# A change to a kernel

A Trainium2 kernel in raw Bass. Each change is traced through the code before it is run; then its result is given, and at the end why.

## The inputs

The reference program's inputs, by name, type and shape:

~~~text
L0_attn_x: float32 [2, 4096, 512]
L0_attn_Wq: float32 [512, 512]
L0_attn_Wk: float32 [512, 512]
L0_attn_Wv: float32 [512, 512]
L0_attn_Wa: float32 [512, 16]
L0_attn_ba: float32 [16]
L0_attn_Wb: float32 [512, 16]
L0_attn_bb: float32 [16]
L0_attn_Wg: float32 [512, 512]
L0_attn_Wo: float32 [512, 512]
L0_attn_g_norm: float32 [512]
L0_ffn_slot_init: float32 [64, 512]
L0_ffn_slot_scale: float32 [64, 1]
L0_ffn_w1: float32 [256, 1024]
L0_ffn_b1: float32 [256]
L0_ffn_w2: float32 [64, 256]
L0_ffn_b2: float32 [64]
L0_ffn_gru_wih: float32 [1536, 512]
L0_ffn_gru_whh: float32 [1536, 512]
L0_ffn_gru_bih: float32 [1536]
L0_ffn_gru_bhh: float32 [1536]
L0_ffn_wv: float32 [512, 512]
L0_ffn_bv: float32 [512]
L0_ffn_wo: float32 [512, 512]
L0_ffn_bo: float32 [512]
L0_ffn_tau: float32 [1]
~~~

## The kernel

This version passes the check below. Parts that the changes do not touch are left out, as marked.

~~~python
import numpy as np
import concourse.bass as bass
from concourse import mybir
from concourse.alu_op_type import AluOpType as ALU
from contextlib import ExitStack
f32 = mybir.dt.float32
i32 = mybir.dt.int32
ACT = mybir.ActivationFunctionType
AX = mybir.AxisListType
B, T, D = 2, 4096, 512
H, HD = 16, 32
NS, HID = 64, 256
P = 128
KC = D // P
NT = T // P
CH = 32
NC = P // CH
BIG = -3.0e38
def build(nc, x, Wq, Wk, Wv, Wa, ba, Wb, bb, Wg, Wo, g_norm, slot_init, slot_scale, w1, b1, w2, b2,
          wih, whh, bih, bhh, wv, bv, wo, bo, tau, out):
    ctx = ExitStack()
    with ctx:
        def sb(name, cols, dt=f32):
            return ctx.enter_context(nc.sbuf_tensor(name, [P, cols], dt))
        def sem(name):
            return ctx.enter_context(nc.semaphore(name))
        def sem2(name):
            return [sem(f"{name}{b}") for b in range(B)]
        x2_dram = nc.dram_tensor("x2_scratch", (B, NT, P, D), f32, kind="Internal").ap()
        at_dram = [nc.dram_tensor(f"alphaT_scratch{m}", (NT, P, P), f32, kind="Internal").ap() for m in range(2)]
        n_dram = nc.dram_tensor("n_scratch", (B, H, P, CH), f32, kind="Internal").ap()
        y_dram = nc.dram_tensor("y_scratch", (B, H, P, CH), f32, kind="Internal").ap()
        wih_dram = nc.dram_tensor("wihT_scratch", (P, 12 * D), f32, kind="Internal").ap()
        vo_dram = nc.dram_tensor("voT_scratch", (P, KC * D), f32, kind="Internal").ap()
# ... lines 35 to 37 left out
        w_ab = sb("w_ab", KC * 2 * H)
# ... lines 39 to 47 left out
        before = sb("before", P)
        upto = sb("upto", P)
        after = sb("after", P)
# ... lines 51 to 54 left out
        ab_bias = sb("ab_bias", 2 * H)
# ... lines 56 to 68 left out
        xnT = [sb(f"xnT{b}", D) for b in range(B)]
# ... lines 70 to 89 left out
        def heads(t, n=1):
            return t[:, 0:n * D].rearrange("p (h e) -> p h e", h=H)
        def bc(col):
            return col.unsqueeze(2).to_broadcast([P, H, HD])
        def allheads(mask):
            return mask.unsqueeze(1).to_broadcast([P, H, HD])
        SMALL = {}
        at = 0
# ... lines 98 to 104 left out
        def s(b, name):
            o, n = SMALL[name]
            return sm[b][:, o:o + n]
# ... lines 108 to 111 left out
        AB = [ctx.enter_context(nc.psum_tensor(f"AB{b}", [P, 1024], f32)) for b in range(B)]
        C = [ctx.enter_context(nc.psum_tensor(f"C{b}", [P, 512], f32)) for b in range(B)]
        ST = [ctx.enter_context(nc.psum_tensor(f"ST{b}", [P, 512], f32)) for b in range(B)]
        A = [AB[b][:, 0:512] for b in range(B)]
        Bk = [AB[b][:, 512:1024] for b in range(B)]
        ld = sem("ld")
        ring_in = [sem(f"ring_in{r}") for r in range(4)]
# ... lines 119 to 121 left out
        dve_own, pool_own, act_own = sem("dve_own"), sem("pool_own"), sem("act_own")
        xin_in, at_in, x2_st, at_st = sem2("xin_in"), sem("at_in"), sem2("x2_st"), sem("at_st")
        each = ("ffn_ps x1 bn xn xT_ps xnT k_ps v_ps ab_ps q_ps g_ps ssk kn v_ev qsq ssq q_ev "
                "zi gate e4 dec_ps draw d33 gram_ps s_ps scp y_ps yq "
                "y3 yT_ps yT x2 rbn rrs rxn rxT_ps rxnT h_ps hT lg_ps top ex al").split()
        shared = ("uw qg wo_ps ksq rs rk rq ez ln la be tanh rhsd cum_ps kd kqt kp qaT yv yrs ysq nn gq_ps "
                  "uw_ps kbd pt qe y1_ps xhold ghold rqh").split()
        S = {n: sem2(n) for n in each}
        S.update({n: [sem(n)] * B for n in shared})
        def both(i, b):
            return 2 * i - 1 + b
        sl_ps, sacc, aT_ps, aT = sem("sl_ps"), sem("sacc"), sem("aT_ps"), sem("aT")
        n_out, n_in, y_out, y_in = sem("n_out"), sem("n_in"), sem("y_out"), sem("y_in")
        eye_set, inv, wih_st, wih_in = sem("eye_set"), sem("inv"), sem("wih_st"), sem("wih_in")
# ... lines 136 to 138 left out
        def stand_alone(e):
            e.sem_inc(carriers, 1)
        class Own:
            def __init__(self, e, sm_):
                self.e, self.sem, self.base, self.n = e, sm_, 0, 0
            def __call__(self, ins):
                ins.then_inc(self.sem, 1)
                self.n += 1
                self.e.wait_ge(self.sem, self.base + self.n)
        jobs = []
        for j in range(2):
            jobs.append((w1[j * P:(j + 1) * P, 0:D], P, KC, ("w1", j)))
        jobs.append((w2, NS, 2, ("w2", 0)))
        for j in range(4):
            jobs.append((wo[j * P:(j + 1) * P, :], P, KC, ("wo", j)))
# ... lines 154 to 158 left out
        NJ = len(jobs)
        HSJ = [j for j in range(NJ) if jobs[j][3][0] == "hs"][0]
        rings = [kn[0], kn[1], qs[0], qs[1]]
        tps = [A[0], A[1], Bk[0], Bk[1]]
        woT = vk[0]
        hsT = gate[0]
        whh_ring = [gate[1], dr[0]]
        wih_region = [(kqT[0], 2), (kqT[1], 2), (qg[0], 2), (qg[1], 2), (bd[1], 4)]
        def wihT_at(k, j):
            n = 3 * k + j
            for buf, cols in wih_region:
                if n < cols:
                    return buf[:, n * D:(n + 1) * D]
                n -= cols
        def woT_at(k):
            return (vk[0], vk[1])[k // 2][:, (k % 2) * D:(k % 2 + 1) * D]
        def dest(j):
            kind, r = jobs[j][3]
            if kind == "w1":
                return w1T[:, :].rearrange("p (k n) -> p k n", k=KC)[:, :, r * P:(r + 1) * P]
            if kind == "w2":
                return w2T[:, :].rearrange("p (k n) -> p k n", k=2)
            if kind == "hs":
                return hsT[:, :].rearrange("p (k n) -> p k n", k=KC)
            if kind == "whh":
                return whh_ring[r % 2][:, :].rearrange("p (k n) -> p k n", k=KC)
            return None
        LD = 16 * 20
        b1c = ss[0]
        wvn = [pk[k // 2][:, (k % 2) * D:(k % 2 + 1) * D] for k in range(KC)]
        w1b = [nblk[:, 0:D], nblk[:, D:2 * D]]
        bhh_t, bih_t = (yblk, xnT[0]), (qa[1], xnT[1])
        bv_c, bo_t = ss[1], u[1]
        mean_t, prod_t = scr[0], scr[1]
        ssc = sm[0][:, 0:1]
        taut = sm[0][:, 1:2]
        def ring_user(j, n):
            seen = 0
            for jj in range(NJ):
                if jobs[jj][0] is not None:
                    if seen == n - 4:
                        return jj + 1
                    seen += 1
        def ring_no(j):
            return sum(1 for jj in range(j) if jobs[jj][0] is not None)
        def diagonal(b, c):
            return bd[b][CH * c:CH * (c + 1), :].rearrange("p (h m) -> p h m", h=H)[:, :, CH * c:CH * (c + 1)]
        def gh_part(pe, mm, r, j):
            pe.wait_ge(wt_ev, HSJ + 2 + r)
            if r >= 2:
                pe.wait_ge(gh_ev, r - 1)
            for k in range(KC):
                last = mm(C[r % 2][:, 0:P], hsT[:, k * P:(k + 1) * P], whh_ring[r % 2][:, k * P:(k + 1) * P],
                          start=(k == 0), stop=(k == KC - 1))
            last.then_inc(gh_ps, 1)
        giT, gr, gz, gn, ht, hTT = kn[0], qs[0], qs[1], gate[0], gate[1], kn[1]
        NMID = 4
        def mid(e, m):
            o_pe, o_act, o_dve = 4 * m, 5 * m, 7 * m
            if e is nc.tensor:
                mm, tr = nc.tensor.matmul, nc.tensor.transpose
                e.wait_ge(mid_dve, o_dve + 1)
                e.wait_ge(aT, NT * (m + 1))
                for k in range(KC):
                    last = tr(Bk[0][:, k * P:(k + 1) * P], ht[:, k * P:(k + 1) * P], ident[:, :])
                last.then_inc(mid_pe, 1)
                e.wait_ge(mid_act, o_act + 1)
                if m == 1:
                    e.wait_ge(wih_in, 16 * (len(wih_region) + 1))
                for j, dst in enumerate((A[0], A[1], C[0])):
                    for k in range(KC):
                        last = mm(dst[:, :], giT[:, k * P:(k + 1) * P], wihT_at(k, j),
                                  start=(k == 0), stop=(k == KC - 1))
                last.then_inc(mid_pe, 1)
                e.wait_ge(mid_dve, o_dve + 6)
                for k in range(KC):
                    last = tr(Bk[0][:, k * P:(k + 1) * P], ht[:, k * P:(k + 1) * P], ident[:, :])
                last.then_inc(mid_pe, 1)
                e.wait_ge(mid_act, o_act + 5)
                for k in range(KC):
                    last = mm(Bk[1][:, :], hTT[:, k * P:(k + 1) * P], voT[:, k * D:(k + 1) * D],
                              start=(k == 0), stop=(k == KC - 1))
                last.then_inc(mid_pe, 1)
                e.wait_ge(mid_dve, o_dve + 7)
            elif e is nc.scalar:
                act = nc.scalar.activation
                e.wait_ge(mid_pe, o_pe + 1)
                act(giT[:, :], Bk[0][:, :], ACT.Copy).then_inc(mid_act, 1)
                e.wait_ge(mid_dve, o_dve + 2)
                act(gr[:, :], gr[:, :], ACT.Sigmoid).then_inc(mid_act, 1)
                e.wait_ge(mid_dve, o_dve + 3)
                act(gz[:, :], gz[:, :], ACT.Sigmoid).then_inc(mid_act, 1)
                e.wait_ge(mid_dve, o_dve + 4)
                act(gn[:, :], gn[:, :], ACT.Tanh).then_inc(mid_act, 1)
                e.wait_ge(mid_pe, o_pe + 3)
                act(hTT[:, :], Bk[0][:, :], ACT.Copy).then_inc(mid_act, 1)
        @block.sync
        def _(sp):
            def load(dst, src):
                sp.dma_start(dst, src, allow_slow_non_contiguous=True).then_inc(ld, 16)
            load(hs[0:NS, :], slot_init)
            load(hs[NS:P, :], slot_init)
            load(ssc[0:NS, :], slot_scale)
            load(ssc[NS:P, :], slot_scale)
            load(taut, tau.partition_broadcast(P))
            load(b1c[:, 0:2], b1.rearrange("(j p) -> p j", p=P))
            load(b2s[:, :], b2.partition_broadcast(P))
            load(bv_c[:, 0:KC], bv.rearrange("(j p) -> p j", p=P))
            load(bo_t[:, :], bo.partition_broadcast(P))
            load(ab_bias[:, 0:H], ba.partition_broadcast(P))
            load(ab_bias[:, H:2 * H], bb.partition_broadcast(P))
            load(gcol[:, :], g_norm.rearrange("(j p) -> p j", p=P))
            load(bih_t[0][:, :], bih[0:2 * D].partition_broadcast(P))
# ... lines 272 to 290 left out
            for m, w in enumerate((Wk, Wv, Wq, Wg)):
                load(w4[:, :, m, :], w.rearrange("(k p) n -> p k n", p=P))
            wab = w_ab[:, :].rearrange("p (k m n) -> p k m n", k=KC, m=2)
            for m, w in enumerate((Wa, Wb)):
                load(wab[:, :, m, :], w.rearrange("(k p) n -> p k n", p=P))
            def load_x(src, n, i, free):
                for b in range(B):
                    if free is not None:
                        sp.wait_ge(free[b], i)
                    sp.dma_start(xin[b][:, :], src[b, bass.ds(n, 1), :, :].rearrange("o p d -> (o p) d"))\
                        .then_inc(xin_in[b], 16)
            def store_at(m, n, count):
                sp.wait_ge(aT, count)
                sp.dma_start(at_dram[m][bass.ds(n, 1), :, :].rearrange("o p d -> (o p) d"), aT_out[:, :])\
                    .then_inc(at_st, 16)
# ... lines 306 to 325 left out
            def load_at(m, n):
                sp.dma_start(aT_in[:, :], at_dram[m][bass.ds(n, 1), :, :].rearrange("o p d -> (o p) d"))\
                    .then_inc(at_in, 16)
            def prefetch(m):
                load_x(x_t, m, m, S["x1"])
                load_at(0, m)
# ... lines 332 to 385 left out
        def _(pe):
# ... lines 387 to 407 left out
            pe.wait_ge(gh_ev, 12)
            mm(C[0][:, :], aT_in[0:NS, :], hs[0:NS, :], start=True, stop=True).then_inc(set_pe, 1)
            for k in range(KC):
                if k >= 2:
# ... lines 412 to 419 left out
            def transpose_to(dst, src):
                for k in range(KC):
                    last = tr(dst[:, k * P:(k + 1) * P], src[:, k * P:(k + 1) * P], ident[:, :])
                return last
            def route_xT(j, n, dst, src, bs=range(B)):
                for b in bs:
                    pe.wait_ge(S["rxn"][b], n)
                    if j is not None:
                        pe.wait_ge(S["yT"][b], j)
                    transpose_to(dst[b], src[b]).then_inc(S["rxT_ps"][b], 1)
            def route_hidden(j, n, dst, bs=range(B)):
                for b in bs:
                    pe.wait_ge(S["rxnT"][b], n)
                    if j is not None:
                        pe.wait_ge(S["x2"][b], j)
                    for j2 in range(2):
                        for k in range(KC):
                            last = mm(dst[b][:, j2 * P:(j2 + 1) * P], w1T[:, k * HID + j2 * P:k * HID + (j2 + 1) * P],
                                      xnT[b][:, k * P:(k + 1) * P], start=(k == 0), stop=(k == KC - 1))
                    last.then_inc(S["h_ps"][b], 1)
            def route_logits(j, n):
                for b in range(B):
                    if j is None and b == 0:
                        pe.wait_ge(aT, n - 1)
                    pe.wait_ge(S["hT"][b], n)
                    for j2 in range(2):
                        last = mm(Bk[b][:, HID:HID + NS], hT[b][:, j2 * P:(j2 + 1) * P], w2T[:, j2 * NS:(j2 + 1) * NS],
                                  start=(j2 == 0), stop=(j2 == 1))
                    last.then_inc(S["lg_ps"][b], 1)
            def route_slots(j, n, src):
                if j is None:
                    pe.wait_ge(sacc, n - 1)
                for b in range(B):
                    pe.wait_ge(S["al"][b], n)
                    al = alpha[:, b * NS:(b + 1) * NS]
                    mm(A[0][b * NS:(b + 1) * NS, :], al, src[b][:, :], start=True, stop=True)
                    last = mm(A[1][b * NS:(b + 1) * NS, 0:1], al, ones[:, 0:1], start=True, stop=True)
                last.then_inc(sl_ps, 1)
                tr(Bk[0][:, 3 * P:4 * P], alpha[:, :], ident[:, :]).then_inc(aT_ps, 1)
            def pass1_pe(n, odd, more):
                route_logits(None, n)
                if more:
                    route_xT(None, n + 1, C, rx[1 - odd])
                    route_hidden(None, n + 1, ST)
                route_slots(None, n, rx[odd])
# ... lines 465 to 467 left out
            with pe.Fori(1, NT // 2) as i:
                pass1_pe(2 * i - 1, 1, True)
                pass1_pe(2 * i, 0, True)
            pass1_pe(NT - 1, 1, True)
            pass1_pe(NT, 0, False)
            mid(pe, 0)
            def h32(t, c, h, w, o, n):
                return t[CH * c:CH * (c + 1), h * w + o:h * w + o + n]
            def blocks(b, rhs):
                for h in range(H):
                    last = mm(AB[b][:, h * 2 * HD:(h + 1) * 2 * HD], bd[b][:, h * P:(h + 1) * P],
                              rhs[:, h * 2 * HD:(h + 1) * 2 * HD], start=True, stop=True)
                return last
            def project(b, m, dst):
                for k in range(KC):
                    last = mm(dst, xnT[b][:, k * P:(k + 1) * P], w_kvqg[:, (k * 4 + m) * D:(k * 4 + m + 1) * D],
                              start=(k == 0), stop=(k == KC - 1))
                return last
            def first_ffn(m, free, count):
                for b in range(B):
                    if free is not None:
                        pe.wait_ge(S[free][b], count)
                    pe.wait_ge(at_in, 16 * m)
                    mm(C[b][:, :], aT_in[b * NS:(b + 1) * NS, :], sv[b * NS:(b + 1) * NS, :], start=True, stop=True)\
                        .then_inc(S["ffn_ps"][b], 1)
            def first_xT(m):
                for b in range(B):
                    pe.wait_ge(S["xn"][b], m)
                    transpose_to(C[b], xn[b]).then_inc(S["xT_ps"][b], 1)
            def first_k(m):
                for b in range(B):
                    pe.wait_ge(S["xnT"][b], m)
                    project(b, 0, C[b][:, :]).then_inc(S["k_ps"][b], 1)
            def project_q(b, n):
                pe.wait_ge(S["kn"][b], n)
                project(b, 2, C[b][:, :]).then_inc(S["q_ps"][b], 1)
            def project_v(b, n):
                pe.wait_ge(S["q_ev"][b], n)
                project(b, 1, C[b][:, :]).then_inc(S["v_ps"][b], 1)
            def update(b, j):
                pe.wait_ge(S["scp"][b], NC * (j - 1) + 1)
                stand_alone(pe)
                for c in range(NC):
                    o = CH * ((c + 1) % NC)
                    for h in range(H):
                        mm(ST[b][o:o + CH, h * HD:(h + 1) * HD], h32(pk[b], c, h, 2 * HD, HD, HD),
                           h32(u[b], c, h, HD, 0, HD), start=(h == 0), stop=False, skip_group_check=True)
            def step_pe(n, j, m):
                if n is not None:
                    if j is not None:
                        pe.wait_ge(sacc, j + NT - 1)
                    for b in range(B):
                        for k in range(KC):
                            last = mm(A[b][:, 0:2 * H], xnT[b][:, k * P:(k + 1) * P], w_ab[:, k * 2 * H:(k + 1) * 2 * H],
                                      start=(k == 0), stop=(k == KC - 1))
                        last.then_inc(S["ab_ps"][b], 1)
                    project_q(0, n)
                    if j is not None:
                        pe.wait_ge(aT, j + NT - 1)
                    for b in range(B):
                        pe.wait_ge(S["la"][b], both(n, b))
                        for m2, mask in enumerate((before, upto, after, chunk)):
                            last = mm(A[b][:, 64 + m2 * H:64 + (m2 + 1) * H], mask[:, :], s(b, "la"), start=True, stop=True)
                        last.then_inc(S["cum_ps"][b], 1)
                    for b in range(B):
                        pe.wait_ge(S["rhsd"][b], both(n, b))
                        mm(Bk[b][:, :], after[:, :], dr[b][:, :], start=True, stop=True).then_inc(S["dec_ps"][b], 1)
                    project_q(1, n)
                if j is not None:
                    pe.wait_ge(aT, j + NT - 1)
                    pe.wait_ge(y_in, 16 * B * NC * j)
                    for b in range(B):
                        pe.wait_ge(S["kp"][b], both(j, b))
                        if n is not None:
                            pe.wait_ge(S["e4"][b], n)
                            pe.wait_ge(S["draw"][b], n)
                        else:
                            pe.wait_ge(sacc, j + NT - 1)
                        blocks(b, vk[b]).then_inc(S["uw_ps"][b], 1)
                if n is not None:
                    project_v(0, n)
                if j is not None:
                    for b in range(B):
                        pe.wait_ge(S["uw"][b], both(j, b))
                        pe.wait_ge(S["kd"][b], both(j, b))
                        blocks(b, pk[b]).then_inc(S["gq_ps"][b], 1)
                for b in range(B):
                    if n is not None:
                        pe.wait_ge(S["kbd"][b], both(n, b))
                        if j is not None:
                            pe.wait_ge(S["qg"][b], both(j, b))
                        else:
                            pe.wait_ge(S["e4"][b], n)
                            pe.wait_ge(S["draw"][b], n)
                        blocks(b, kqT[b]).then_inc(S["gram_ps"][b], 1)
                if j is not None:
                    update(0, j)
                    update(1, j)
                if n is not None:
                    project_v(1, n)
                for b in range(B):
                    if j is not None:
# ... lines 570 to 572 left out
                        for h in range(H):
                            for c in range(NC):
                                last = mm(h32(C[b], c, h, HD, 0, HD), h32(pk[b], c, h, 2 * HD, 0, CH),
                                          h32(u[b], c, h, HD, 0, HD), start=(h == 0), stop=False, skip_group_check=True)
                        last.then_inc(S["y1_ps"][b], 1)
                def project_g(first, last):
                    if n is None:
                        return
                    for q in range(first, last):
                        b, k = q // KC, q % KC
                        if k == 0:
                            pe.wait_ge(S["pt"][b], both(n, b))
                        ins = mm(Bk[b][:, :], xnT[b][:, k * P:(k + 1) * P], w_kvqg[:, (k * 4 + 3) * D:(k * 4 + 4) * D],
                                 start=(k == 0), stop=(k == KC - 1))
                        if k == KC - 1:
                            ins.then_inc(S["g_ps"][b], 1)
                G_UPTO = (0, 3, 6, 8, 8)
                for c in range(NC):
                    if j is not None:
                        for b in range(B):
# ... lines 593 to 597 left out
                            for h in range(H):
                                last = mm(ST[b][o:o + CH, h * HD:(h + 1) * HD], h32(qg[b], c, h, 2 * HD, HD, HD),
                                          h32(ss[b], c, h, HD, 0, HD), start=False, stop=True, skip_group_check=True)
                            last.then_inc(S["s_ps"][b], 1)
                            for h in range(H):
                                last = mm(h32(C[b], c, h, HD, 0, HD), h32(qg[b], c, h, 2 * HD, 0, CH),
                                          h32(ss[b], c, h, HD, 0, HD), start=False, stop=True, skip_group_check=True)
                            if c == NC - 1:
                                last.then_inc(S["y_ps"][b], 1)
# ... lines 607 to 612 left out
                if j is not None:
# ... lines 614 to 618 left out
                    for b in range(B):
# ... lines 620 to 622 left out
                        for k in range(KC):
                            last = mm(Bk[b][:, :], xnT[b][:, k * P:(k + 1) * P], w_out[:, k * D:(k + 1) * D],
                                      start=(k == 0), stop=(k == KC - 1))
                        last.then_inc(S["wo_ps"][b], 1)
# ... lines 627 to 645 left out
            with pe.Fori(NT + 1, 2 * NT + 1) as i:
                for b in range(B):
                    pe.wait_ge(at_in, 16 * i)
                    pe.wait_ge(S["x1"][b], i - 1)
                    mm(C[b][:, :], aT_in[b * NS:(b + 1) * NS, :], sv[b * NS:(b + 1) * NS, :], start=True, stop=True)\
                        .then_inc(S["ffn_ps"][b], 1)
        @block.scalar
        def _(sc):
            act = nc.scalar.activation
            own = Own(sc, act_own)
            for j in range(0, NJ):
# ... lines 657 to 661 left out
                if kind in ("wo", "wih"):
                    for k in range(KC):
                        to = woT_at(k)[:, r * P:(r + 1) * P] if kind == "wo" else wihT_at(k, r // 4)[:, r % 4 * P:(r % 4 + 1) * P]
                        last = act(to, view[:, k, :], ACT.Copy)
                    last.then_inc(wt_ev, 1)
                else:
                    act(dest(j), view, ACT.Copy).then_inc(wt_ev, 1)
            def move(dst, src, n, ps, done):
                sc.wait_ge(ps, n)
                act(dst, src, ACT.Copy).then_inc(done, 1)
            def route_move_x(n, src, bs=range(B)):
                for b in bs:
                    move(xnT[b][:, :], src[b][:, :], n, S["rxT_ps"][b], S["rxnT"][b])
            def route_gelu(n, src):
                for b in range(B):
                    sc.wait_ge(S["h_ps"][b], n)
                    for j in range(2):
                        last = act(hT[b][:, j * P:(j + 1) * P], src[b][:, j * P:(j + 1) * P], ACT.Gelu, bias=h_bias[:, j:j + 1])
                    last.then_inc(S["hT"][b], 1)
            def route_exp(n):
                for b in range(B):
                    sc.wait_ge(S["top"][b], n)
                    act(lgt[b][:, 2 * NS:3 * NS], lgt[b][:, 0:NS], ACT.Exp, bias=s(b, "negm")).then_inc(S["ex"][b], 1)
            def route_aT(n):
                sc.wait_ge(aT_ps, n)
                sc.wait_ge(at_st, 16 * (n - 1))
                act(aT_out[:, :], Bk[0][:, 3 * P:4 * P], ACT.Copy).then_inc(aT, 1)
            sc.wait_ge(ready, 1)
            route_move_x(1, C)
            route_gelu(1, ST)
            with sc.Fori(1, NT) as i:
                route_move_x(i + 1, C)
                route_exp(i)
                route_gelu(i + 1, ST)
                route_aT(i)
            route_exp(NT)
            route_aT(NT)
            mid(sc, 0)
            def move_first(m):
                for b in range(B):
                    move(xnT[b][:, :], C[b][:, :], m, S["xT_ps"][b], S["xnT"][b])
            def square_k(m):
                for b in range(B):
                    sc.wait_ge(S["k_ps"][b], m)
                    act(scr[b][:, :], C[b][:, :], ACT.Square).then_inc(S["ksq"][b], 1)
            def move_state(j, b, c):
                sc.wait_ge(S["s_ps"][b], NC * (j - 1) + c)
                act(ss[b][CH * c:CH * (c + 1), :], ST[b][CH * c:CH * (c + 1), :], ACT.Copy).then_inc(S["scp"][b], 1)
            def step_act(n, j, m):
                if j is not None:
                    for b in range(B):
                        move_state(j, b, 0)
                if n is not None:
                    for b in range(B):
                        sc.wait_ge(S["zi"][b], n)
                        act(s(b, "ez"), s(b, "zi"), ACT.Exp).then_inc(S["ez"][b], 1)
                    for b in range(B):
                        sc.wait_ge(S["ez"][b], both(n, b))
                        act(s(b, "ln"), s(b, "ez")[:, 0:H], ACT.Ln, bias=1.0).then_inc(S["ln"][b], 1)
                    def move_q(b):
                        sc.wait_ge(S["q_ps"][b], n)
                        act(qs[b][:, :], C[b][:, :], ACT.Copy)
                        sc.wait_ge(S["ssk"][b], n)
                        act(scr[b][:, :], C[b][:, :], ACT.Square).then_inc(S["q_ev"][b], 1)
                    move_q(0)
                    for b in range(B):
                        sc.wait_ge(S["cum_ps"][b], both(n, b))
                        act(s(b, "e4"), A[b][:, 64:64 + 4 * H], ACT.Exp).then_inc(S["e4"][b], 1)
                    for b in range(B):
                        sc.wait_ge(S["dec_ps"][b], n)
                        act(dr[b][:, :], Bk[b][:, :], ACT.Exp).then_inc(S["draw"][b], 1)
                    move_q(1)
                def move_v(b):
                    if n is None:
                        return
                    if j is not None:
                        sc.wait_ge(S["uw_ps"][b], both(j, b))
                    move(heads(vk[b], 2)[:, :, 0:HD], C[b][:, :].rearrange("p (h e) -> p h e", h=H), n,
                         S["v_ps"][b], S["v_ev"][b])
                if j is not None:
                    for b in range(B):
                        sc.wait_ge(S["uw_ps"][b], both(j, b))
                        for c in range(NC):
                            act(diagonal(b, c), heads(AB[b], 2)[CH * c:CH * (c + 1), :, HD:2 * HD], ACT.Copy)
                        act(heads(u[b]), heads(AB[b], 2)[:, :, 0:HD], ACT.Copy).then_inc(S["uw"][b], 1)
                move_v(0)
                if n is not None:
                    for b in range(B):
                        sc.wait_ge(S["kqt"][b], both(n, b))
                        if j is not None:
                            sc.wait_ge(S["gq_ps"][b], both(j, b))
                        for c in range(NC):
                            last = act(diagonal(b, c), heads(kqT[b], 2)[CH * c:CH * (c + 1), :, 0:HD], ACT.Copy)
                        last.then_inc(S["kbd"][b], 1)
                move_v(1)
                def tanh_g(b):
                    if n is not None:
                        sc.wait_ge(S["g_ps"][b], n)
                        sc.wait_ge(S["qe"][b], both(n, b))
                        act(scr[b][:, :], Bk[b][:, :], ACT.Tanh, scale=0.5).then_inc(S["tanh"][b], 1)
                for c in range(1, NC):
                    if j is not None:
                        for b in range(B):
                            move_state(j, b, c)
                    if c >= NC - B:
                        tanh_g(c - (NC - B))
                if j is not None:
                    for b in range(B):
                        sc.wait_ge(S["yq"][b], j)
                        act(u[b][:, :], kn[b][:, :], ACT.Square, accum_out=s(b, "ys")).then_inc(S["ysq"][b], 1)
                    for b in range(B):
                        move(xnT[b][:, :], A[b][:, :], j, S["yT_ps"][b], S["yT"][b])
                    for b in range(B):
                        sc.wait_ge(S["x2"][b], j)
                        sc.dma_start(x2_dram[b, bass.ds(j - 1, 1), :, :].rearrange("o p d -> (o p) d"), xh[b][:, :])\
                            .then_inc(x2_st[b], 16)
                        route_move_x(j + NT, A, (b,))
                    route_gelu(j + NT, Bk)
                if m is not None:
                    move_first(m)
# ... lines 782 to 797 left out
        def _(pl):
# ... lines 799 to 805 left out
            def power(dst, a, n):
                return g.tensor_tensor(dst, a, half[:, 0:n], ALU.pow)
            def rstd(b, n, bn, rs):
                pl.wait_ge(S[bn][b], n)
                stand_alone(pl)
                own(g.tensor_scalar(s(b, "vs"), s(b, "mv")[:, 1:2], 1e-5, None, ALU.add))
                power(s(b, "rstd"), s(b, "vs"), 1).then_inc(S[rs][b], 1)
            pl.wait_ge(ready, 1)
# ... lines 814 to 819 left out
            def hold(dst, src):
                return g.tensor_copy(dst, src)
            def step_pool(n, j, m):
                if n is not None:
                    for b in range(B):
                        pl.wait_ge(S["la"][b], both(n, b))
                        g.tensor_tensor(heads(dr[b]), bc(s(b, "la")), allheads(tri[:, :]), ALU.mult).then_inc(S["rhsd"][b], 1)
                    for b in range(B):
                        pl.wait_ge(S["ssq"][b], n)
# ... lines 829 to 841 left out
                    for b in range(B):
                        if j is not None:
                            pl.wait_ge(S["qg"][b], both(j, b))
                        pl.wait_ge(S["e4"][b], n)
                        g.tensor_tensor(heads(qa[b], 2)[:, :, HD:2 * HD], bc(s(b, "e4")[:, 3 * H:4 * H]),
                                        allheads(eye32[:, :]), ALU.mult).then_inc(S["qaT"][b], 1)
# ... lines 848 to 883 left out
            def over_k(m):
                for b in range(B):
                    pl.wait_ge(S["ssk"][b], m)
                    power(s(b, "rk"), s(b, "ssk"), H).then_inc(S["rk"][b], 1)
# ... lines 888 to 891 left out
            PER = 1 + 2 * 4
# ... lines 893 to 901 left out
        def _(ve):
# ... lines 903 to 963 left out
            def moments(b, src, bn):
                own(v.bn_stats(s(b, "stats"), src))
                stand_alone(ve)
                v.bn_aggr(s(b, "mv"), s(b, "stats")).then_inc(bn, 1)
            def route_moments(n, src, b):
                if src is xin:
                    ve.wait_ge(xin_in[b], 16 * n)
                else:
                    ve.wait_ge(S["x2"][b], n - NT)
                stand_alone(ve)
                moments(b, src[b][:, :], S["rbn"][b])
            def route_normalise(n, src, dst, b):
                ve.wait_ge(S["rrs"][b], n)
                ts(dst[b][:, :], src[b][:, :], s(b, "mv")[:, 0:1], s(b, "rstd"), ALU.subtract, ALU.mult)\
                    .then_inc(S["rxn"][b], 1)
            def route_top(n):
                for b in range(B):
                    lg, rep = lgt[b][:, 0:NS], lgt[b][:, NS:2 * NS]
                    ve.wait_ge(S["lg_ps"][b], n)
                    own(stt(lg, Bk[b][:, HID:HID + NS], itau[:, :], b2s[:, :], ALU.mult, ALU.add))
                    stand_alone(ve)
                    own(v.max(s(b, "top"), lg))
                    ts(s(b, "negm"), s(b, "top")[:, 0:1], -1.0, None, ALU.mult).then_inc(S["top"][b], 1)
                    stand_alone(ve)
                    own(v.match_replace(out=rep, in_to_replace=s(b, "top"), in_values=lg, imm_value=BIG))
                    own(tt(rep, lg, rep, ALU.not_equal))
            def route_weights(n):
                for b in range(B):
                    e, al = lgt[b][:, 2 * NS:3 * NS], alpha[:, b * NS:(b + 1) * NS]
                    ve.wait_ge(S["ex"][b], n)
                    own(tt(lgt[b][:, 0:NS], e, lgt[b][:, NS:2 * NS], ALU.mult))
                    own(v.tensor_reduce(s(b, "den"), lgt[b][:, 0:NS], AX.X, ALU.add))
                    own(v.reciprocal(s(b, "rden"), s(b, "den")))
                    ve.wait_ge(aT_ps, n - 1)
                    ts(al, lgt[b][:, 0:NS], s(b, "rden"), None, ALU.mult).then_inc(S["al"][b], 1)
            def route_sums(n):
                ve.wait_ge(sl_ps, n)
                tt(slotacc[:, 0:D], slotacc[:, 0:D], A[0][:, :], ALU.add)
                tt(slotacc[:, D:D + 1], slotacc[:, D:D + 1], A[1][:, 0:1], ALU.add).then_inc(sacc, 1)
            def pass1_dve(n, odd, more):
                route_top(n)
                if more:
                    for b in range(B):
                        route_moments(n + 2, xin, b)
                route_weights(n)
                route_sums(n)
                if more:
                    for b in range(B):
                        route_normalise(n + 2, xin, rx[odd], b)
            ROUTE = 2 * (1 + 1 + 1 + 1 + 1 + 3)
# ... lines 1014 to 1020 left out
            with ve.Fori(1, NT // 2) as i:
                own.base, own.n = base0 + 2 * ROUTE * (i - 1), 0
                pass1_dve(2 * i - 1, 1, True)
                pass1_dve(2 * i, 0, True)
                assert own.n == 2 * ROUTE
            own.base, own.n = 0, base0 + 2 * ROUTE * (NT // 2 - 1)
            pass1_dve(NT - 1, 1, False)
            pass1_dve(NT, 0, False)
            def mid_dve_part(m):
                o_pe, o_act = 4 * m, 5 * m
                ve.wait_ge(sacc, NT * (m + 1))
                own(ts(s(0, "den"), slotacc[:, D:D + 1], 1e-8, None, ALU.add))
                own(v.reciprocal(s(0, "rden"), s(0, "den")))
                own(ts(ht[:, :], slotacc[:, 0:D], s(0, "rden"), None, ALU.mult))
                own(v.memset(slotacc[:, :], 0.0))
                ve.nop().then_inc(mid_dve, 1)
                ve.wait_ge(mid_pe, o_pe + 2)
                tt(gr[:, :], A[0][:, :], gh[:, 0:D], ALU.add).then_inc(mid_dve, 1)
                tt(gz[:, :], A[1][:, :], gh[:, D:2 * D], ALU.add).then_inc(mid_dve, 1)
                own(tt(gn[:, :], C[0][:, :], bih_n[:, :], ALU.add))
                ve.wait_ge(mid_act, o_act + 2)
                own(tt(gr[:, :], gr[:, :], gh[:, 2 * D:3 * D], ALU.mult))
                tt(gn[:, :], gn[:, :], gr[:, :], ALU.add).then_inc(mid_dve, 1)
                ve.wait_ge(mid_act, o_act + 4)
                own(tt(gr[:, :], hs[:, :], gn[:, :], ALU.subtract))
                own(tt(gz[:, :], gz[:, :], gr[:, :], ALU.mult))
                own(tt(ht[:, :], gn[:, :], gz[:, :], ALU.add))
                ve.nop().then_inc(mid_dve, 2)
                ve.wait_ge(mid_pe, o_pe + 4)
                stt(sv[:, :], Bk[1][:, :], 0.5, bvo[:, :], ALU.mult, ALU.add).then_inc(mid_dve, 1)
            mid_dve_part(0)
            def first_x1(m, held):
                for b in range(B):
                    ve.wait_ge(S["ffn_ps"][b], m)
                    ve.wait_ge(xin_in[b], 16 * (m + NT))
                    if held:
                        ve.wait_ge(S["xhold"][b], both(m - 1, b))
                    tt(xc[b][:, :], xin[b][:, :], C[b][:, :], ALU.add).then_inc(S["x1"][b], 1)
                    ve.wait_ge(S["x1"][b], m)
                    moments(b, xc[b][:, :], S["bn"][b])
                for b in range(B):
                    ve.wait_ge(S["rs"][b], both(m, b))
                    ts(xn[b][:, :], xc[b][:, :], s(b, "mv")[:, 0:1], s(b, "rstd"), ALU.subtract, ALU.mult)\
                        .then_inc(S["xn"][b], 1)
            def invert(n, first, last):
                if n is None:
                    return
                if first == 0:
                    ve.wait_ge(eye_set, n)
                    ve.wait_ge(n_in, 16 * n)
                N = nblk[:, :].rearrange("p (s t) -> p s t", s=CH)
                Y = yblk[:, :].rearrange("p (r t) -> p r t", r=CH)
                for s_ in range(first, last):
                    rows, cols = s_ + 1, CH - 1 - s_
                    o = outer[:, 0:rows * cols].rearrange("p (r t) -> p r t", r=rows)
                    own(tt(o, Y[:, 0:rows, s_:s_ + 1].to_broadcast([P, rows, cols]),
                           N[:, s_:s_ + 1, s_ + 1:CH].to_broadcast([P, rows, cols]), ALU.mult))
                    ins = tt(Y[:, 0:rows, s_ + 1:CH], Y[:, 0:rows, s_ + 1:CH], o, ALU.subtract)
                    if s_ < CH - 2:
                        own(ins)
                    else:
                        ins.then_inc(inv, 1)
            def square_sums(m, b):
                ve.wait_ge(S["ksq"][b], both(m, b))
                own(v.tensor_reduce(s(b, "ssk"), heads(scr[b]), AX.X, ALU.add))
                ts(s(b, "ssk"), s(b, "ssk"), 1e-24, None, ALU.max).then_inc(S["ssk"][b], 1)
            def first_k(m):
                for b in range(B):
                    ve.wait_ge(S["rk"][b], both(m, b))
                    tt(heads(kn[b]), C[b][:, :].rearrange("p (h e) -> p h e", h=H), bc(s(b, "rk")), ALU.mult)\
                        .then_inc(S["kn"][b], 1)
                for b in range(B):
                    ve.wait_ge(S["kn"][b], m)
                    v.transpose(heads(kqT[b], 2)[:, :, 0:HD], heads(kn[b]))
            def step_dve(n, j, m):
                if n is not None:
                    for b in range(B):
                        ve.wait_ge(S["ab_ps"][b], n)
                        own(tt(s(b, "ab"), A[b][:, 0:2 * H], ab_bias[:, :], ALU.add))
                        za, zb = s(b, "ab")[:, 0:H], s(b, "ab")[:, H:2 * H]
                        stt(s(b, "zi")[:, 0:H], za, -1.0, za, ALU.mult, ALU.min)
                        ts(s(b, "zi")[:, H:2 * H], zb, -1.0, 80.0, ALU.mult, ALU.min).then_inc(S["zi"][b], 1)
                    for b in range(B):
                        ve.wait_ge(S["ln"][b], both(n, b))
                        stt(s(b, "la"), s(b, "ab")[:, 0:H], 0.0, s(b, "ln"), ALU.min, ALU.subtract).then_inc(S["la"][b], 1)
                        own(ts(s(b, "opb"), s(b, "ez")[:, H:2 * H], 1.0, None, ALU.add))
                        v.reciprocal(s(b, "be"), s(b, "opb")).then_inc(S["be"][b], 1)
                if n is not None:
                    for b in range(B):
                        ve.wait_ge(S["q_ev"][b], n)
                        own(v.tensor_reduce(s(b, "ssq"), heads(scr[b]), AX.X, ALU.add))
                        ts(s(b, "ssq"), s(b, "ssq"), 1e-24, None, ALU.max).then_inc(S["ssq"][b], 1)
                        v.transpose(heads(kqT[b], 2)[:, :, HD:2 * HD], heads(qs[b])).then_inc(S["kqt"][b], 1)
                if j is not None:
                    for b in range(B):
                        ve.wait_ge(S["gq_ps"][b], both(j, b))
                        ve.wait_ge(S["qaT"][b], both(j, b))
                        tt(qg[b][:, :], qa[b][:, :], AB[b][:, :], ALU.subtract).then_inc(S["qg"][b], 1)
                if n is not None:
                    for b in range(B):
                        ve.wait_ge(S["e4"][b], n)
                        if j is not None:
                            ve.wait_ge(S["uw_ps"][b], both(j, b))
                        tt(heads(vk[b], 2)[:, :, HD:2 * HD], heads(kn[b]), bc(s(b, "e4")[:, 0:H]), ALU.mult)\
                            .then_inc(S["kp"][b], 1)
                    for b in range(B):
                        if j is not None:
                            ve.wait_ge(S["qg"][b], both(j, b))
                        own(tt(heads(scr[b]), heads(qs[b]), bc(s(b, "e4")[:, H:2 * H]), ALU.mult))
                        v.transpose(heads(qa[b], 2)[:, :, 0:HD], heads(scr[b])).then_inc(S["qe"][b], 1)
                    for b in range(B):
                        ve.wait_ge(S["gram_ps"][b], n)
                        ve.wait_ge(S["d33"][b], n)
                        tt(heads(nn[b]), AB[b][:, :].rearrange("p (h e) -> p h e", h=H)[:, :, 0:HD],
                           D33[b][:, :, 0:HD], ALU.mult).then_inc(S["nn"][b], 1)
                invert(n, 0, 8)
                if n is not None:
                    for b in range(B):
# ... lines 1139 to 1143 left out
                for b in range(B):
                    if n is not None:
                        ve.wait_ge(S["tanh"][b], both(n, b))
                        if j is not None:
                            ve.wait_ge(S["ghold"][b], both(n - 1, b))
                        stt(gate[b][:, :], scr[b][:, :], 1.0, Bk[b][:, :], ALU.add, ALU.mult).then_inc(S["gate"][b], 1)
                    if b == 0:
                        invert(n, 15, 18)
                if j is not None:
# ... lines 1153 to 1159 left out
                    for b in range(B):
                        ve.wait_ge(S["ysq"][b], both(j, b))
                        ts(s(b, "yv"), s(b, "ys"), 1.0 / D, 1e-5, ALU.mult, ALU.add).then_inc(S["yv"][b], 1)
                    for b in range(B):
                        ve.wait_ge(S["yrs"][b], both(j, b))
# ... lines 1165 to 1167 left out
                if j is not None:
                    for b in range(B):
                        ve.wait_ge(S["wo_ps"][b], both(j, b))
                        ve.wait_ge(S["xhold"][b], both(j, b))
                        tt(xh[b][:, :], xh[b][:, :], Bk[b][:, :], ALU.add).then_inc(S["x2"][b], 1)
                        route_moments(j + NT, xh, b)
                        route_normalise(j + NT, xh, qs, b)
                if m is not None:
                    first_x1(m, True)
                if j is not None:
                    route_top(j + NT)
# ... lines 1179 to 1199 left out
            PER = ROUTE + 2 * 6 + 2 * (CH - 1) - 1
# ... lines 1201 to 1209 left out
            with ve.Fori(NT + 1, 2 * NT + 1) as i:
                for b in range(B):
                    ve.wait_ge(S["ffn_ps"][b], i)
                    ve.wait_ge(xin_in[b], 16 * (i + NT))
                    ve.wait_ge(x2_st[b], 16 * (i - 1))
                    tt(xc[b][:, :], xin[b][:, :], C[b][:, :], ALU.add).then_inc(S["x1"][b], 1)
_INS = ['L0_attn_x', 'L0_attn_Wq', 'L0_attn_Wk', 'L0_attn_Wv', 'L0_attn_Wa', 'L0_attn_ba', 'L0_attn_Wb', 'L0_attn_bb',
        'L0_attn_Wg', 'L0_attn_Wo', 'L0_attn_g_norm', 'L0_ffn_slot_init', 'L0_ffn_slot_scale', 'L0_ffn_w1', 'L0_ffn_b1',
        'L0_ffn_w2', 'L0_ffn_b2', 'L0_ffn_gru_wih', 'L0_ffn_gru_whh', 'L0_ffn_gru_bih', 'L0_ffn_gru_bhh', 'L0_ffn_wv',
        'L0_ffn_bv', 'L0_ffn_wo', 'L0_ffn_bo', 'L0_ffn_tau']
_OUTS = [((B, T, D), 'float32')]
def kernel(**inputs):
# ... lines 1222 to 1227 left out
    for name in _INS:
        a = _np.ascontiguousarray(inputs[name])
        arrays[f"in_{name}_dram"] = a
        args.append(nc.dram_tensor(f"in_{name}_dram", a.shape, _mybir.dt.from_np(a.dtype), kind="ExternalInput").ap())
    for i, (shape, dtype) in enumerate(_OUTS):
        dt = _mybir.dt.from_np(_np.dtype(dtype))
        args.append(nc.dram_tensor(f"out_{i}_dram", shape, dt, kind="ExternalOutput").ap())
# ... lines 1235 to 1239 left out
~~~

## The check

Each version is built for the chip and then run in the instruction-level simulator with its race detector on. The run must end, and the outputs must be finite and agree with the reference within bounds. A version can fail by a data race, a semaphore race, a deadlock, NaN or inf, wrong values, a read of memory that it has not written, or a refusal by the build. The simulator fills memory that was never written with NaN and refuses most reads of bytes that still belong to an earlier tile. The race detector takes semaphore waits and drains, with what follows from them, as order. Queue order serves between TensorE's matmuls and transposes, except in the row-tile case below; on another engine it does not order a compute instruction's write after an earlier compute instruction's read, whatever the distance. It also counts as data races, when nothing orders them, two engines on one PSUM bank and 32-partition quadrant, reads included; two matmuls from different row tiles of one tiling mode into one bank and quadrant; and two Pool instructions in which different Q7 cores both read or both write the same 16 partitions, the cores being counted from each operand's start partition. A wait on an engine's compute instruction covers its earlier compute instructions. Most reads of SBUF or PSUM bytes last written under another tensor's name are refused, padding included.

## Change 1, to the kernel above

~~~diff
--- before.py
+++ after.py
@@ -201,6 +201,9 @@
                     seen += 1
         def ring_no(j):
             return sum(1 for jj in range(j) if jobs[jj][0] is not None)
+        def ab_place(b):
+            at = HID + NS + b * 2 * H
+            return Bk[1][:, at:at + 2 * H]
         def diagonal(b, c):
             return bd[b][CH * c:CH * (c + 1), :].rearrange("p (h m) -> p h m", h=H)[:, :, CH * c:CH * (c + 1)]
         def gh_part(pe, mm, r, j):
@@ -514,20 +517,19 @@
                            h32(u[b], c, h, HD, 0, HD), start=(h == 0), stop=False, skip_group_check=True)
             def step_pe(n, j, m):
                 if n is not None:
-                    if j is not None:
-                        pe.wait_ge(sacc, j + NT - 1)
                     for b in range(B):
                         for k in range(KC):
-                            last = mm(A[b][:, 0:2 * H], xnT[b][:, k * P:(k + 1) * P], w_ab[:, k * 2 * H:(k + 1) * 2 * H],
+                            last = mm(ab_place(b), xnT[b][:, k * P:(k + 1) * P], w_ab[:, k * 2 * H:(k + 1) * 2 * H],
                                       start=(k == 0), stop=(k == KC - 1))
                         last.then_inc(S["ab_ps"][b], 1)
                     project_q(0, n)
                     if j is not None:
+                        pe.wait_ge(sacc, j + NT - 1)
                         pe.wait_ge(aT, j + NT - 1)
                     for b in range(B):
                         pe.wait_ge(S["la"][b], both(n, b))
                         for m2, mask in enumerate((before, upto, after, chunk)):
-                            last = mm(A[b][:, 64 + m2 * H:64 + (m2 + 1) * H], mask[:, :], s(b, "la"), start=True, stop=True)
+                            last = mm(A[b][:, m2 * H:(m2 + 1) * H], mask[:, :], s(b, "la"), start=True, stop=True)
                         last.then_inc(S["cum_ps"][b], 1)
                     for b in range(B):
                         pe.wait_ge(S["rhsd"][b], both(n, b))
@@ -726,7 +728,7 @@
                     move_q(0)
                     for b in range(B):
                         sc.wait_ge(S["cum_ps"][b], both(n, b))
-                        act(s(b, "e4"), A[b][:, 64:64 + 4 * H], ACT.Exp).then_inc(S["e4"][b], 1)
+                        act(s(b, "e4"), A[b][:, 0:4 * H], ACT.Exp).then_inc(S["e4"][b], 1)
                     for b in range(B):
                         sc.wait_ge(S["dec_ps"][b], n)
                         act(dr[b][:, :], Bk[b][:, :], ACT.Exp).then_inc(S["draw"][b], 1)
@@ -1096,7 +1098,7 @@
                 if n is not None:
                     for b in range(B):
                         ve.wait_ge(S["ab_ps"][b], n)
-                        own(tt(s(b, "ab"), A[b][:, 0:2 * H], ab_bias[:, :], ALU.add))
+                        own(tt(s(b, "ab"), ab_place(b), ab_bias[:, :], ALU.add))
                         za, zb = s(b, "ab")[:, 0:H], s(b, "ab")[:, H:2 * H]
                         stt(s(b, "zi")[:, 0:H], za, -1.0, za, ALU.mult, ALU.min)
                         ts(s(b, "zi")[:, H:2 * H], zb, -1.0, 80.0, ALU.mult, ALU.min).then_inc(S["zi"][b], 1)
~~~

### Trace

1. The hunks in order:
   - `ab_place(b)` is new. With HID=256, NS=64, H=16 it gives `Bk[1]` columns 320:352 for b=0 and 352:384 for b=1.
   - In `step_pe`, the ab matmuls move from `A[b][:, 0:32]` to `ab_place(b)`, and the `sacc` wait moves from before them to beside the `aT` wait.
   - The cum matmuls move from `A[b]` columns 64:128 to 0:64.
   - The `e4` activation reads `A[b][:, 0:4 * H]`.
   - The DVE add reads `ab_place(b)`.

2. Shapes and bounds. `Bk[1]` is `AB[1][:, 512:1024]`, which is one 2 KiB bank. Columns 320:384 lie inside it, and each output is 32 fp32 wide. The add takes one PSUM input, `ab_place(b)`, and one SBUF input, `ab_bias`, so it is legal on VectorE. The cum writes for m2=0..3 fill 0:16, 16:32, 32:48 and 48:64. The ACT read of 0:64 matches these, so the values and the e4 slices keep their meaning.

3. Is the moved `sacc` wait still early enough? It guards `A[0]` and `A[1]`, which `route_sums` reads before `.then_inc(sacc, 1)`. The ab matmuls no longer touch A. The first write into A in this part of the step is cum, and it comes after `pe.wait_ge(sacc, j + NT - 1)`. For j=1 that value is 32, which matches the 32 pass-1 increments. `project_q(0, n)` writes C[0]. The move holds for A.

4. What may still be using `Bk[1]` when ab is written? In the first step, n=1 and j=None, the last reader is the `stt(sv...)` in `mid_dve_part`. `mid` on PE ends with `e.wait_ge(mid_dve, o_dve + 7)`, so that read is finished. In later steps the logits are read from `Bk[1][:, 256:320]` by `route_top`, which comes ahead of the `al` increments. `route_slots` waits for `S["al"][b]`. The call that places it within `step_pe` is in left-out lines, so later steps rest on that unseen order. `route_aT` reads `Bk[0]` only, a different bank.

5. What of the later writer of that bank? The dec matmul writes all of `Bk[1]` after `S["rhsd"][1]`. That follows la[1] from DVE, which DVE issues after it has read both ab results, with an `own` wait after each. The dec write is therefore ordered after both ab reads.

6. Do the two ab groups disturb each other through the written-bits? The group for b=0 runs k=0..3 and is complete before the group for b=1 issues its `start=True` matmul. The Trainium skill's PSUM page says such a start clears bits over the bank and leaves data alone. No later matmul of the two groups adds to columns 320:352, so the values survive.

7. Is the DVE read of b=0 ordered against the PE writes of b=1? Previously these were `A[0]` and `A[1]`, banks of two separate tensors. Both are now in `Bk[1]`. The PE sequence for n=1 is:
   - four matmuls into 320:352, then `last.then_inc(S["ab_ps"][0], 1)`;
   - at once, with no wait between, four matmuls into 352:384, then ab_ps[1] += 1.

   DVE runs `ve.wait_ge(S["ab_ps"][b], n)` with b=0, n=1, then `tt(s(b, "ab"), ab_place(b), ab_bias[:, :], ALU.add)`. `ab_ps` is in `each`, so `sem2` gives two semaphores. Reaching ab_ps[0] = 1 says nothing about the b=1 group.

8. Could another wait supply that order? For the write to come before the read, DVE would need something PE signals after the b=1 group. Ahead of this add, DVE's printed `first_k` waits on `rk` and `kn`. `rk` follows `ssk`, `ksq` and `k_ps`, and `k_ps` precedes ab on PE. For the read to come before the write, PE would need a wait on DVE between the two groups, and the loop body contains none. `project_q(0, n)`, with its `kn` wait, stands after both groups. The question stays open in both directions.

9. Do the bytes being disjoint help? Columns 320:352 and 352:384 do not overlap, but both accesses span partitions 0 to 127, so they share all four quadrants of one bank. The PSUM page of the Trainium skill states that TensorE writing while VectorE reads one bank and quadrant is a collision even at disjoint columns. The check counts it as a data race. The same pair recurs at n=2, a middle n=16 and n=32.

10. The remaining places. cum for b=0 writes `A[0]`, while DVE may still be reading ab in `Bk[1]`; these are banks of different tensors. ACT reads `A[b]` after `cum_ps`, with its own count `both(n, b)`. No semaphore count changes and no wait becomes unreachable, so no deadlock appears.

11. Weighing. One fault stands: the unordered PE write of ab for b=1 against the DVE read of ab for b=0 in the bank of `Bk[1]`. It is present from the first step, on every schedule as far as ordering goes. Values and counts look sound. The forecast is a data race reported as a PSUM bank conflict.

Verdict before the run: it fails with a data race (chance of passing: 4 in 100).

### Result

The version failed with a data race.

~~~text
PsumBankConflict: PSUM bank conflict (core 0): DVE READ(AB1) and the earlier PE WRITE(AB1) both use PSUM bank 3, partitions 0-31, and nothing orders them: the earlier instruction is PE instruction #1301 and engine DVE is only synchronized with PE instructions through #1297.
Prior Instruction I-919 :  PE Matmult out=[dt.float32@AB1_set+864:[[1024, 128], [1, 32]]] in=[dt.float32@w_ab_set+96:[[128, 128], [1, 32]], dt.float32@xnT1_set+384:[[512, 128], [1, 128]]] start_tensor_calc=False stop_tensor_calc=True tile_size=(128, 128) tile_position=(0, 0)  update:S[ab_ps1]++1
Current Instruction I-4811 : DVE TensorTensor wait:S[ab_ps0]>=1 out=[dt.float32@sm0_set+90:[[352, 128], [1, 32]]] in=[dt.float32@AB1_set+832:[[1024, 128], [1, 32]], dt.float32@ab_bias_set:[[32, 128], [1, 32]]] op=AluOpType.add  update:S[dve_own]++1
~~~

## Trying a fix

Step 7 found this fault. DVE reads `AB1` from 832, which is `Bk[1]` column 320, having waited only for `ab_ps0`, hence PE through #1297. PE #1301 writes from 864, column 352, and signals `ab_ps1`. DVE must await both groups before its first add.

~~~diff
--- before.py
+++ after.py
@@ -1099,4 +1099,5 @@
                     for b in range(B):
                         ve.wait_ge(S["ab_ps"][b], n)
+                    for b in range(B):
                         own(tt(s(b, "ab"), ab_place(b), ab_bias[:, :], ALU.add))
                         za, zb = s(b, "ab")[:, 0:H], s(b, "ab")[:, H:2 * H]
~~~

With `ab_ps` of both b awaited, every ab matmul precedes either add. The second group needs nothing from these adds, so no deadlock arises, and no increment or `own` count changes. The dec write into `Bk[1]` still follows `la`. The remaining risk is an earlier reader of `Bk[1]` in a later step; `xn`, behind the gate read, and `al`, behind the logits read, likely cover it, though the calls are left out. Chance of passing: 88 in 100.

The patched version passed the check.

The run confirms that waiting for both `ab_ps` semaphores before either add removes the conflict, with no second fault behind it; the patched version was not run on a chip. The patch cures the fault and keeps the whole change. It gives up the overlap of the b=0 add with the b=1 ab matmuls. The forecast's cover for later steps rested on left-out calls; the pass fits it.

## Why change 1 failed

The deciding rule is that two engines may not be in one PSUM bank and quadrant unordered, whatever the columns; it comes from the Trainium skill's PSUM page, and the check applies it. Before the change, `A[0]` and `A[1]` were banks of two tensors, so waiting on each semaphore in turn was enough. A chip is exposed too: the page reports PSUM_COLLISION and wrong data for colliding reads. How often the two overlap here was not run.

The trace in hindsight. The forecast before the first run was right. Steps 7 and 9 decided it.

Step 10 is false where it says "DVE may still be reading ab in `Bk[1]`" while cum for b=0 writes `A[0]`. Cum first waits on `S["la"][b]`, and DVE issues `la` in a loop after both ab adds, each completed through `own`. Those reads are finished by then.

Step 8's open question is settled by the failing run: neither direction was ordered. Step 4 rested on left-out lines for where `route_slots` is called; the patched version's pass fits its reading but does not show those lines.

To carry over. When results with one semaphore each are moved from separate PSUM banks into one shared bank, check that each read by another engine is ordered, by a wait on one side or the other, against every matmul group that writes the same bank and quadrant, not only against the group whose columns it reads.
